# A change to a kernel

A Trainium2 kernel in raw Bass. Each change is traced through the code before it is run; then its result is given, and at the end why.

## The inputs

From the reference program:

~~~python
kernel_name = 'mk_early_fusion_d1_tok_img768_r4_0cab35'
~~~

The reference program's inputs, by name, type and shape:

~~~text
x: float32 [4, 3, 96, 96]
txt: float32 [4, 512, 192]
L0_tok_W: float32 [192, 768]
L0_tok_b: float32 [192]
L0_tok_class_token: float32 [1, 192]
L0_tok_pos_embedding: float32 [37, 192]
L0_attn_w_qkv: float32 [192, 576]
L0_attn_b_qkv: float32 [576]
L0_attn_w_out: float32 [192, 192]
L0_attn_b_out: float32 [192]
L0_attn_w_mem: float32 [192, 192]
L0_attn_b_mem: float32 [192]
L0_attn_memory: float32 [1, 64, 192]
L0_ffn_router_w: float32 [8, 192]
L0_ffn_w1: float32 [8, 192, 768]
L0_ffn_w2: float32 [8, 768, 192]
~~~

## The kernel

This version passes the check below. Parts that the changes do not touch are left out, as marked.

~~~python
from contextlib import ExitStack
import concourse.bass as bass
from concourse import mybir
from concourse.alu_op_type import AluOpType as ALU
F32 = mybir.dt.float32
BF16 = mybir.dt.bfloat16
U32 = mybir.dt.uint32
I32 = mybir.dt.int32
F32R = mybir.dt.float32r
ACT = mybir.ActivationFunctionType
AX = mybir.AxisListType.X
P = 128
B = 4
D = 192
DL = D - P
H, HD = 12, 16
NPATCH = 36
NIMG = NPATCH + 1
NTXT = 512
T = NIMG + NTXT
TT = 5
NT = B * TT
# ... lines 23 to 25 left out
GH = 4
G = H // GH
# ... lines 28 to 32 left out
QC = 183
NC = T // QC
VW = 32
NE, DFF, TOPK = 8, 768, 2
FC = DFF // P
SLOT_TILES = (B * T * TOPK + NE * (P - 1)) // P
EXP_TILES = (B * T + P - 1) // P
# ... lines 40 to 46 stand in the diff
R = 3
PB = 4
C_ID, C_TRI, C_ONE = 0, P, 2 * P
C_PREF = 3 * P
C_TAU = C_PREF + NE
C_K = C_TAU + SLOT_TILES
# ... lines 53 to 69 stand in the diff
        "rstd": 2.0, "ln2": 0.3, "ln2T": 0.3, "router": 0.4, "whi": 2.0, "wload": 0.5}
LAG = 0.21
MODE = 0.11
# ... lines 73 to 84 left out
def needs(s):
    kind, i = s[0], s[1]
    batch = G * NC * TT
# ... lines 88 to 114 left out
    if kind == "value":
        return [("exp", i)] + ([("keep", i // TT - 1)] if i % TT == 0 and i else [])
    if kind == "keep":
        b = i // (G * NC)
# ... lines 119 to 126 stand in the diff
    if kind == "ln2":
        return [("rstd", i // TT)]
    return [(before[kind], i)] if kind in before else []
class Clocks:
# ... lines 131 to 133 left out
        self.at = {("refined", 0): 0.0}
    def on(self, engine, cost, ready=0.0):
        self.now[engine] = max(self.now[engine], ready) + cost
        return self.now[engine]
    def ready(self, s):
        when = 0.0
        for k in needs(s):
            if k not in self.at:
                return None
            if not (s[0] == "score" and k[0] == "value"):
                when = max(when, self.at[k])
        return when
    def idle(self, s):
        when, i = self.ready(s), s[1]
# ... lines 148 to 155 left out
    def issue(self, s):
        kind, i, at, on = s[0], s[1], self.at, self.on
        when, end, done = self.ready(s), None, None
# ... lines 159 to 174 left out
        elif kind in ("ln1", "ln2"):
# ... lines 176 to 178 left out
        elif kind in ("xT", "attT", "ln2T"):
# ... lines 180 to 182 left out
        elif kind in ("qk", "v"):
# ... lines 184 to 213 left out
        elif kind == "rstd":
            at[s] = on("DVE", 0.9, on("ACT", 3.2, on("DVE", 0.25)))
# ... lines 216 to 224 stand in the diff
def plan():
    front = lambda b: [("ln1", b * TT), ("ln1", b * TT + 1), ("xT", b * TT)] + [s for t in range(TT + 1) for s in (
# ... lines 227 to 231 left out
    merge = lambda b: [s for t in range(TT + 2) for s in (
# ... lines 233 to 235 left out
    gate = lambda b: [("rstd", b)] + [s for t in range(TT + 2) for s in (
# ... lines 237 to 239 left out
    units, NG = TT * NC, B * G
    scores, values, images, maxes, rest, loads, weights = streams = [[] for _ in range(7)]
    def spread(stream, stages, start, end):
        cost = [WORK.get(s[0], 0.1) for s in stages]
        done = 0.0
        for s, c in zip(stages, cost):
            stream.append((start + (end - start) * (done + c / 2) / sum(cost), s))
            done += c
# ... lines 248 to 255 left out
    spread(images, [s for b in range(1, B) for s in [("img", b)] + [("moments", b * TT + t) for t in range(TT)]] +
           [("first", 1)], -20.0, -12.0)
# ... lines 258 to 262 left out
    for b in range(B):
        at = b * G * units
        if b + 1 < B:
            spread(rest, front(b + 1), at, at + units * (1 + PHASE) - LEAD)
# ... lines 267 to 278 stand in the diff
        due = min(x for x, _, _ in first)
        choice = [(clocks.idle(s) + PULL * (x - due), x, n, s) for x, n, s in first
                  if x <= due + AHEAD and clocks.idle(s) is not None]
        _, _, n, s = min(choice)
# ... lines 283 to 291 stand in the diff
        "maxT": "A", "norm": "D", "attT": "A", "proj": "D", "ln2T": "A", "router": "D", "rank": "DD"}
def ring_plan():
    place, drains, count = {}, [], {"A": 0, "D": 0}
    for s in [("mem",), ("img", 0), ("memT",)] + ORDER + [("rank",)]:
        for part, who in enumerate(JOBS.get(s[0], "")):
# ... lines 297 to 301 left out
def build(nc, a, out):
    ctx = ExitStack()
    sb = lambda name, shape, dt=F32: ctx.enter_context(nc.sbuf_tensor(name, shape, dt))
    sem = lambda name: ctx.enter_context(nc.semaphore(name))
    with ctx:
        cst = sb("cst", [P, C_N])
        ident, tri, ones = cst[:, C_ID:C_ID + P], cst[:, C_TRI:C_TRI + P], cst[:, C_ONE:C_ONE + P]
        identb = sb("identb", [P, P], BF16)
# ... lines 310 to 316 stand in the diff
        xl = ctx.enter_context(top("xl", [P, 2, 2 * P], F32R))
        yb = ctx.enter_context(top("yb", [P, 2, D]))
        hg = ctx.enter_context(top("hg", [P, 2, DFF]))
        hTh = ctx.enter_context(top("hTh", [P, 2, DFF], F32R))
        hTl = ctx.enter_context(top("hTl", [P, 2, DFF], F32R))
# ... lines 322 to 346 left out
        oh = sb("oh", [P, 2, NT, NE])
        w8 = sb("w8", [P, NT, NE])
        w8b = sb("w8b", [P, NT, NE])
        posn = sb("posn", [P, NT, NE])
        both = sb("both", [P, NT, NE])
        m12 = sb("m12", [P, 2, NT])
# ... lines 353 to 371 stand in the diff
        row1 = sb("row1", [P, SLOT_TILES])
# ... lines 373 to 379 stand in the diff
            for sl in range(2):
                qst.append(asb(f"qst{sl}", [P, H, T], BF16))
                kst.append(asb(f"kst{sl}", [P, H, KEYS], BF16))
                val.append(asb(f"val{sl}", [P, 6, H, VW]))
                if sl == 0:
                    qk = asb("qk", [P, 2, 2 * D])
# ... lines 386 to 403 stand in the diff
        ring = [rings[:, i, :] for i in range(R)]
        swap = nc.dram_tensor("parts_transposed", (B, 2 * D, 3, KEYS), BF16, kind="Internal").ap()
# ... lines 406 to 412 stand in the diff
        s_dr = {"A": sem("s_drain_act"), "D": sem("s_drain_dve")}
        s_chain = sem("s_chain")
        s_achain = sem("s_achain")
        s_const = sem("s_const")
        s_var, s_r0 = sem("s_var"), sem("s_r0")
        s_xn = sem("s_xn")
# ... lines 419 to 422 left out
        s_swap = sem("s_swap_stored")
        s_load = [sem(f"s_stacked_group{j}") for j in range(G)]
        s_neg = sem("s_neg")
        s_mrow = sem("s_mrow")
        s_moff = sem("s_moff")
        s_score, s_exp, s_value, s_keep = sem("s_score"), sem("s_exp"), sem("s_value"), sem("s_keep")
        s_att = sem("s_att")
        s_ln2 = sem("s_ln2")
        s_shift, s_p = sem("s_shift"), sem("s_p")
# ... lines 432 to 438 stand in the diff
        s_mx, s_mxT = sem("s_slot_xT_ps"), sem("s_slot_xT")
        s_h, s_g, s_hTp = sem("s_hidden"), sem("s_gelu"), sem("s_hiddenT_ps")
        s_hThi, s_hT = sem("s_hiddenT_high"), sem("s_hiddenT")
        s_y, s_ysum, s_ysb = sem("s_y"), sem("s_y_sum"), sem("s_y_sbuf")
        s_acc = sem("s_accumulated")
        W = DFF // 2
        N_CONST = 14
        def bank(key):
            return ring[PLACE[key] % R]
        def job_free(eng, key):
            k = PLACE[key] - R
            if k >= 0:
                who, n = DRAINS[k]
                eng.wait_ge(s_dr[who], n)
        def job_done(eng, key):
            eng.wait_ge(s_ring, PLACE[key] + 1)
# ... lines 455 to 460 stand in the diff
        @block.sync
        def _(sp):
            sp.dma_start(cst[:], a["cst"]).then_inc(ld_cst, 16)
            def load(dst, src, done):
                sp.dma_start(dst[0][:], a[src][0:P, :]).then_inc(done, 16)
                sp.dma_start(dst[1][:], a[src][P:P + dst[1].shape[0], :]).then_inc(done, 16)
# ... lines 467 to 485 left out
            for s in ORDER:
# ... lines 487 to 509 left out
                elif s[0] == "ln2":
# ... lines 511 to 514 left out
                    sp.wait_ge(s_ln2, i + 1)
                    sp.dma_start(out[r:r + n, :], h_all[0:n, i, :]).then_inc(s_hst, 16)
                    sp.dma_start(xrow[r:r + n, 0:D], xn[0:n, i, :]).then_inc(s_xst, 16)
# ... lines 518 to 533 stand in the diff
                (v[:], 0.0), (v[:, 0:TT - 1, :, HD:HD + 1], 1.0),
                (v[0:NIMG, TT - 1:TT, :, HD:HD + 1], 1.0), (v[MEM:P, TT:TT + 1, :, HD:HD + 1], 1.0))] + [
                     (xT[1][DL:DL + 1, :, :], 1.0), (qk[0:MEM, 0, 0:D], 0.0), (mv[:], 1.0), (mx[:], 0.0),
                     (mt[:], 0.0), (logit[:], 0.0)]
            for k, (dst, v) in enumerate(fills):
                pool.memset(dst, v).then_inc(s_const, 1)
                pool.wait_ge(s_const, k + 1)
            steps = [0]
            def link(ins):
# ... lines 543 to 548 stand in the diff
                    _, i, step = s
                    n = rows_of(i % TT)
                    high, middle, low = (qkp[0:n, i % 2, part, :] for part in range(3))
# ... lines 552 to 556 left out
                    else:
                        link(pool.tensor_copy(middle, rest[0:n, :]))
                        link(pool.tensor_tensor(low, rest[0:n, :], middle, ALU.subtract))
# ... lines 560 to 597 stand in the diff
                pool.wait_ge(s_ysb, i + 1)
                if i == 0:
                    pool.wait_ge(s_hst, 16 * (NT + 1))
# ... lines 601 to 607 left out
        def _(act):
# ... lines 609 to 642 left out
            for s in ORDER:
# ... lines 644 to 681 left out
                elif kind == "score":
                    n = s[1]
                    act.wait_ge(s_score, n + 1)
                    if n >= PB:
                        act.wait_ge(s_value, n - PB + 1)
                    act.activation(pr[:, n % PB], psS[:, n % 2, :, 0:2 * QC], ACT.Exp, scale=HD ** -0.5).then_inc(s_exp, 1)
                elif kind == "keep":
                    c = s[1]
                    g, q = divmod(c, NC)
                    b = g // G
# ... lines 692 to 698 stand in the diff
                    act.activation(w8b[:], w8[:], ACT.Exp).then_inc(s_p, 1)
# ... lines 700 to 721 stand in the diff
                act.wait_ge(s_h, i + 1)
                act.wait_ge(s_hTp, i - 1) if not isinstance(i, int) or i >= 2 else None
                act.activation(hg[:, cur, :].rearrange("p (a f) -> p a f", a=2), psS[:, cur, :, 0:W], ACT.Gelu_apprx_tanh).then_inc(s_g, 1)
            def high(i, cur):
                act.wait_ge(s_hTp, i + 1)
                act.wait_ge(s_y, i - 1) if not isinstance(i, int) or i >= 2 else None
                for half in range(2):
                    act.activation(hTh[:, cur, half * W:(half + 1) * W], ring[1 + half][:, 0:W], ACT.Copy).then_inc(s_hThi, 1)
            def result(i, cur):
                act.wait_ge(s_ysum, i + 1)
                act.wait_ge(s_acc, 16 * i - 16) if not isinstance(i, int) or i >= 2 else None
# ... lines 733 to 738 stand in the diff
                    gelu(i + 1, 1 - cur)
# ... lines 740 to 749 left out
        def _(pe):
# ... lines 751 to 784 left out
            for s in ORDER:
# ... lines 786 to 854 left out
                elif kind == "value":
# ... lines 856 to 873 left out
                    ins.then_inc(s_value, 1)
                elif kind == "norm":
                    l = s[2]
                    if t == 0:
                        pe.wait_ge(s_keep, (b + 1) * G * NC)
# ... lines 879 to 885 stand in the diff
                    job_free(pe, s + (0,))
                    transpose2(bank(s + (0,)), att[0:n, i % 2, :], n).then_inc(s_ring, 1)
                elif kind == "proj":
                    drained(pe, ("attT", i, 0))
                    job_free(pe, s + (0,))
                    group(bank(s + (0,))[0:n, 0:D], [(xT[k][:, i % 2, 0:n], wout[k][:]) for k in range(2)]).then_inc(s_ring, 1)
                elif kind == "ln2T":
                    pe.wait_ge(s_ln2, i + 1)
                    job_free(pe, s + (0,))
                    transpose2(bank(s + (0,)), xn[0:n, i, :], n).then_inc(s_ring, 1)
                elif kind == "router":
                    drained(pe, ("ln2T", i, 0))
                    job_free(pe, s + (0,))
# ... lines 899 to 913 stand in the diff
                return pe.value_load(tex[0:1, bass.ds(i, 1)], min_val=0, max_val=NE - 1)
            def slot_T(i, cur, pair, down_next=False):
                pe.wait_ge(s_mxT, 1) if isinstance(i, int) and i == 1 else None
                pe.wait_ge(s_x[cur], 16 * (pair + 1))
                pe.transpose(ring[0][:, 0:P], mx_in[:, cur, 0:P], ident)
                if down_next:
                    pe.wait_ge(s_hT, 2 * i - 3)
# ... lines 921 to 932 stand in the diff
                for c in range(FC):
                    ins = pe.transpose(ring[1 + c // 3][:, (c % 3) * P:(c % 3 + 1) * P], hg[:, cur, c * P:(c + 1) * P], ident)
                ins.then_inc(s_hTp, 1)
            def down(i, cur, e):
# ... lines 937 to 950 stand in the diff
            up(0, 0, load_expert(0))
# ... lines 952 to 957 stand in the diff
                    e, e2 = load_expert(i), load_expert(i + 2)
                    slot_T(i + 2, u, pair + 1, True)
# ... lines 960 to 969 left out
        def _(dve):
            steps = [0]
            def link(ins):
                steps[0] += 1
                ins.then_inc(s_chain, 1)
                dve.wait_ge(s_chain, steps[0])
# ... lines 976 to 1080 left out
                    dve.tensor_tensor(prod[0:n, l], src[:, :, :, 0:HD], r, ALU.mult).then_inc(s_dr["D"], 1)
# ... lines 1082 to 1091 left out
                    dve.tensor_tensor(h_all[0:n, i, :], bank(s + (0,))[0:n, 0:D], h_all[0:n, i, :], ALU.add).then_inc(s_dr["D"], 1)
# ... lines 1093 to 1102 left out
                    dve.tensor_copy(logit[0:n, i, :], bank(s + (0,))[0:n, 0:NE]).then_inc(s_dr["D"], 1)
            drained(dve, ("router", NT - 1, 0))
            wide = lambda x: x.rearrange("p (i o) -> p i o", o=1).to_broadcast([P, NT, NE])
            pref = cst[:, C_PREF:C_PREF + NE].rearrange("p (o e) -> p o e", o=1).to_broadcast([P, NT, NE])
            work = logit
            for c in range(2):
# ... lines 1109 to 1114 left out
                if c == 0:
                    link(dve.tensor_scalar(w8b[:], oh[:, 0], -3.0e38, None, ALU.mult))
# ... lines 1117 to 1202 stand in the diff
                dve.tensor_copy(xh[:, cur, :], ring[0][:, 0:2 * P]).then_inc(s_xh, 1)
                dve.wait_ge(s_xh, i + 1)
                dve.tensor_tensor(xl[:, cur, :], ring[0][:, 0:2 * P], xh[:, cur, :], ALU.subtract).then_inc(s_mxT, 1)
            def low(i, cur):
                for half in range(2):
                    cols = slice(half * W, (half + 1) * W)
# ... lines 1209 to 1211 left out
            def total(i, cur):
# ... lines 1213 to 1232 left out
def kernel(x, txt, L0_tok_W, L0_tok_b, L0_tok_class_token, L0_tok_pos_embedding, L0_attn_w_qkv, L0_attn_b_qkv,
# ... lines 1234 to 1243 left out
    patchT = np.zeros((PC, P, B, NIMG), x.dtype)
    patchT[:, :, :, 1:] = pt.reshape(PC, P, B, NPATCH)
# ... lines 1246 to 1255 stand in the diff
    cst[0, C_SEL] = 1
    cst[1, C_SEL + 1:C_SEL + NIMG] = 1
# ... lines 1258 to 1266 stand in the diff
    mem = f(L0_attn_memory)[0]
    arrays = {
# ... lines 1269 to 1284 left out
    ins, aps = {}, {}
# ... lines 1286 to 1293 left out
~~~

## The check

Each version is built for the chip and then run in the instruction-level simulator with its race detector on. The run must end, and the outputs must be finite and agree with the reference within bounds. A version can fail by a data race, a semaphore race, a deadlock, NaN or inf, wrong values, a read of memory that it has not written, or a refusal by the build. The simulator fills memory that was never written with NaN and refuses most reads of bytes that still belong to an earlier tile.

## Change 1, to the kernel above

~~~diff
--- before.py
+++ after.py
@@ -40,7 +40,8 @@
 EPS = 1e-5
 NROWS = B * T + P
 HOTS = 10
-SW = 1536
+STEP = 1.5 * P * 2.0 ** 23
+SW = 1152
 Q_PARTS, K_PARTS = (0, 0, 0, 1, 1, 2), (0, 1, 2, 0, 1, 0)
 QKC = 2 * D // P
 CHUNKS_OF = ((0, 2), (2, 3))
@@ -53,17 +54,18 @@
 C_VALID = C_K + EXP_TILES
 C_SEL = C_VALID + NT
 C_ROW = C_SEL + NIMG
-C_EMPTY = C_ROW + NT
+C_EMPTY = C_ROW + 2 * NT
 C_COL = C_EMPTY + 1
 C_N = C_COL + P
 def rows_of(t):
     return P if t < TT - 1 else NIMG
-def weight_chunks():
-    cuts = lambda n: [(c, min(SW, n - c)) for c in range(0, n, SW)]
-    return [(w, c, n) for w, total in (("w1a", NE * DFF), ("w1b", NE * DFF), ("w2", NE * FC * D))
-            for c, n in cuts(total)]
-CHUNKS = weight_chunks()
-EARLY = 4
+WEIGHTS = ("w1a", "w1b", "w2")
+CHUNKS = [(e, w) for e in range(NE) for w in WEIGHTS]
+A_HIGH, A_LOW, B_BOTH, W2 = 0, DFF, 2 * DFF, 3 * DFF
+EW = W2 + FC * 2 * D
+EARLY = 11
+BEFORE = 15
+EARLY_DFF = 3 * 3
 LEAD = 16
 PHASE = 0.42
 WORK = {"xT": 0.3, "qk": 1.3, "v": 0.7, "split": 0.75, "stack": 0.5, "max": 0.8, "norm": 0.8, "attT": 0.3, "proj": 1.4,
@@ -119,8 +121,10 @@
         return [("value", i * TT + TT - 1)] + ([("att", (b - 1) * TT - 1)] if b >= 2 else [])
     if kind == "norm":
         return [("keep", (i // TT + 1) * G * NC - 1)] + ([("turned", i - 2)] if i >= 2 and s[2] else [])
-    if kind == "whi" and i == 0:
-        return [("value", (B - 1) * batch - 1), ("load", B - 1, G - 1)]
+    if kind == "wload":
+        return [("value", (B - 1) * batch - 1), ("load", B - 1, G - 1)] + ([("att", (B - 1) * TT - 1)] if i >= EARLY_DFF else [])
+    if kind == "whi":
+        return [("landed", i)]
     before = {"attT": "att", "proj": "attT", "ln2": "rstd", "ln2T": "ln2", "router": "ln2T"}
     if kind == "rstd":
         return [("proj", i * TT + TT - 1)]
@@ -216,9 +220,9 @@
         elif kind == "router":
             done = on("DVE", 0.2, end)
         elif kind == "whi":
-            on("ACT", 1.46)
+            on("ACT", (0.81, 1.62, 1.15)[i % 3], when)
         elif kind == "wload":
-            on("SP", 0.5)
+            at[("landed", i)] = on("SP", 0.5, when) + 5.0
         if done is not None and span(s) is not None and kind not in ("score", "value"):
             self.free[slot] = done
         at.setdefault(s, when)
@@ -267,12 +271,10 @@
             loads += [(at + units * (1 + PHASE) - LEAD + 3.0 * j, ("load", b + 1, j)) for j in range(G)]
         if b > 0:
             spread(rest, merge(b - 1) + gate(b - 1), at + (units * (1 + PHASE) - LEAD if b + 1 < B else 0), at + G * units)
-    w = list(range(EARLY))
-    early = [("wload", k) for k in w[:2]]
-    for k in w:
-        early += [("whi", k)] + ([("wload", k + 2)] if k + 2 in w else [])
-    early += [("wload", EARLY), ("wload", EARLY + 1)]
-    spread(weights, early, (NG - G) * units + 1, NG * units)
+    early = [("wload", k) for k in range(EARLY_DFF)] + [("whi", k) for k in range(EARLY_DFF)]
+    spread(weights, early, (NG - G) * units + 1, (NG - 1) * units)
+    spread(weights, [("wload", k) for k in range(EARLY_DFF, EARLY)] + [("whi", k) for k in range(EARLY_DFF, EARLY)],
+           (NG - 1) * units, NG * units - 4)
     order, clocks, head = [], Clocks(), [0] * len(streams)
     while any(h < len(x) for h, x in zip(head, streams)):
         first = [(x[h][0], n, x[h][1]) for n, (h, x) in enumerate(zip(head, streams)) if h < len(x)]
@@ -283,9 +285,8 @@
         clocks.issue(s)
         order.append(s)
         head[n] += 1
-    late = [[("whi", k)] + ([("wload", k + 2)] if k + 2 < len(CHUNKS) else []) for k in range(EARLY, len(CHUNKS))]
-    order += sum(late[0:2], []) + merge(B - 1) + sum(late[2:4], []) + gate(B - 1)
-    order += sum(late[4:5], []) + [("gates",)] + sum(late[5:], [])
+    order += merge(B - 1) + gate(B - 1) + [("gates",)] + [("wload", k) for k in range(EARLY, len(CHUNKS))]
+    order += [("whi", k) for k in range(EARLY, len(CHUNKS))]
     return order
 ORDER = plan()
 JOBS = {"img": "D", "mem": "AA", "memT": "AA", "xT": "A", "qk": "A", "v": "A", "stack": "A", "max": "D",
@@ -310,7 +311,8 @@
         top = lambda name, shape, dt=F32: nc.sbuf_tensor(name, shape, dt, side="right")
         with top("rows", [P, 2, NT, D]) as rows:
             h_all, xn = rows[:, 0], rows[:, 1]
-        with top("hot", [P, 2, HOTS, P], F32R) as hot, top("sel", [P, 2, HOTS, 3, SLOT_TILES], F32R) as sel:
+        with (top("first_slots", [P, 3 * 2 * 2 * P]), top("hot", [P, 2 * NT, P], BF16) as hot,
+              top("at", [P, 2 * NT, SLOT_TILES], BF16) as at, top("sel", [P, 2, HOTS, 3, SLOT_TILES], BF16) as sel):
             pass
         mx_in = ctx.enter_context(top("mx_in", [P, 2, 2 * P]))
         xh = ctx.enter_context(top("xh", [P, 2, 2 * P], F32R))
@@ -353,19 +355,23 @@
         dd = sb("dd", [P, NT])
         gsum = sb("gsum", [P, NT])
         gw = sb("gw", [P, 2, NT])
-        pre = sb("pre", [P, 2, NT + 1, NE])
+        upto = sb("upto", [P, NE, NT])
+        keep = sb("keep", [P, NE, NT])
+        one8 = sb("one8", [P, NE])
+        colb = sb("colb", [P, P], BF16)
+        taub = sb("taub", [P, SLOT_TILES], BF16)
+        rowb = sb("rowb", [P, NT, 2], BF16)
+        picked = sb("picked", [P, 2, NT, NE])
         cmp = sb("cmp", [P, NE, EXP_TILES])
         nt_e = sb("nt_e", [P, NE])
-        end = sb("end", [P, 2, NE])
+        end = sb("end", [P, NE])
         base = sb("base", [P, NE])
         slotf = sb("slotf", [P, 2, NT])
-        slot = sb("slot", [P, 2, NT], I32)
-        within_i = sb("within_i", [P, 2, NT], I32)
-        tile_i = sb("tile_i", [P, 2, NT], I32)
-        within = sb("within", [P, 2, NT])
-        tile = sb("tile", [P, 2, NT])
-        weights = sb("weights", [P, 2, NT, 3], F32R)
-        at = sb("at", [P, HOTS, SLOT_TILES])
+        near = sb("near", [P, 2, NT])
+        within = sb("within", [P, 2, NT], BF16)
+        tile = sb("tile", [P, 2, NT], BF16)
+        gparts = sb("gparts", [P, 2, NT, 3], BF16)
+        grest = sb("grest", [P, 2, 2, NT])
         tcmp = sb("tcmp", [P, SLOT_TILES, NE])
         texf = sb("texf", [P, SLOT_TILES])
         tex = sb("tex", [P, SLOT_TILES], I32)
@@ -373,7 +379,7 @@
         rowf = sb("rowf", [P, SLOT_TILES])
         row = sb("row", [P, SLOT_TILES], U32)
         gate_of = sb("gate_of", [P, SLOT_TILES])
-        stage = sb("stage", [P, 2, SW])
+        stage = sb("stage", [P, 2, SW], F32R)
         with ExitStack() as attention:
             asb = lambda name, shape, dt=F32: attention.enter_context(nc.sbuf_tensor(name, shape, dt))
             qst, kst, val = [], [], []
@@ -386,18 +392,17 @@
                     qkp = asb("qk_parts", [P, 2, 3, 2 * D], BF16)
                     rest = asb("rest", [P, 2 * D])
                     partsT = asb("partsT", [P, QKC, 3, KEYS], BF16)
+                    oT = [asb("oT0", [P, G, 2, T])]
             mx = asb("mx", [P, 2, TT, GH])
             mt = asb("mt", [P, 2, TT, GH, 2])
             mp = asb("mp", [P, 2, TT, GH, 4], BF16)
             mrow = asb("mrow", [MROW + 8, T], BF16)
             pr = asb("pr", [P, PB, 2, 2 * QC])
-            oT = asb("oT", [P, 2, G, 2, T])
+            oT.append(asb("oT1", [P, G, 2, T]))
             rec = asb("rec", [P, 2, G, GH])
             prod = asb("prod", [P, 2, G, GH, HD])
             att = asb("att", [P, 2, D])
-        w1a = [sb("w1a_high", [P, NE * DFF], F32R), sb("w1a_low", [P, NE * DFF], F32R)]
-        w1b = sb("w1b", [P, NE * DFF], F32R)
-        w2 = sb("w2", [P, NE * FC, 2, D], F32R)
+        wts = sb("wts", [P, NE, EW], F32R)
         psS = ctx.enter_context(nc.psum_tensor("psS", [P, 2, 2, 512], F32))
         psO = ctx.enter_context(nc.psum_tensor("psO", [P, 512], F32))
         rings = ctx.enter_context(nc.psum_tensor("rings", [P, R, 512], F32))
@@ -406,7 +411,8 @@
         xrow = nc.dram_tensor("normalised", (NROWS, 2 * P), F32, kind="Internal").ap()
         ld_cst, ld_img, ld_first, ld_txt, ld_qkv, ld_mem, ld_out = (sem(n) for n in (
             "ld_cst", "ld_img", "ld_first_txt", "ld_txt", "ld_qkv", "ld_mem", "ld_out"))
-        ld_w = [sem("ld_weights_even"), sem("ld_weights_odd")]
+        ld_w = [sem(f"ld_weights_up{e}") for e in range(NE)]
+        ld_w2 = [sem(f"ld_weights_down{e}") for e in range(NE)]
         s_whi, s_wlo = sem("s_weights_high"), sem("s_weights_low")
         s_hst, s_xst = sem("s_residual_stored"), sem("s_normalised_stored")
         s_ring = sem("s_ring")
@@ -432,7 +438,7 @@
         s_hot = sem("s_hot")
         s_onehot = sem("s_onehot")
         s_list = sem("s_list")
-        s_route = sem("s_route")
+        s_route, s_gates = sem("s_route"), sem("s_gates")
         s_half = sem("s_y_half")
         s_xh = sem("s_slot_xT_high")
         s_x = [sem("s_slot_x_even"), sem("s_slot_x_odd")]
@@ -455,6 +461,12 @@
         def drained(eng, key):
             who, n = DRAINS[PLACE[key]]
             eng.wait_ge(s_dr[who], n)
+        def expert_part(k):
+            e, w = CHUNKS[k]
+            blocks = wts[:, e, W2:EW].rearrange("p (x l d) -> p x l d", l=2, d=D)
+            return {"w1a": (wts[:, e, A_HIGH:A_HIGH + DFF], wts[:, e, A_LOW:A_LOW + DFF]),
+                    "w1b": (wts[0:DL, e, B_BOTH:W2], wts[DL:P, e, B_BOTH:W2]),
+                    "w2": (blocks[:, :, 0, :], blocks[:, :, 1, :])}[w]
         def split_done(eng, i, step):
             eng.wait_ge(*((s_split, 2 * i + step + 1) if i < TT else (s_split_pool, 2 * (i - TT) + step + 1)))
         block = ctx.enter_context(nc.Block())
@@ -518,16 +530,26 @@
                     sp.dma_start(xrow[r:r + n, D:2 * P], xn[0:n, i, P:D]).then_inc(s_xst, 16)
                 elif s[0] == "wload":
                     k = s[1]
-                    w, c, n = CHUNKS[k]
-                    if k >= 2:
-                        sp.wait_ge(s_wlo, k - 1)
+                    e, w = CHUNKS[k]
+                    if k == 0:
+                        sp.wait_ge(s_value, (B - 1) * G * NC * TT)
+                        split_done(sp, NT - 1, 1)
+                        sp.wait_ge(s_swap, 16 * B)
+                    elif k == EARLY_DFF:
+                        sp.wait_ge(s_att, (B - 1) * TT)
+                    elif k == EARLY:
+                        sp.wait_ge(s_value, B * G * NC * TT)
+                    elif k == 3 * (NE - 2) + 2:
+                        job_done(sp, ("attT", NT - 1, 0))
+                    raw = expert_part(k)
                     if w == "w1b":
-                        for half in range(2):
-                            sp.dma_start(stage[half * DL:(half + 1) * DL, k % 2, 0:n],
-                                         a["w1"][P:D, c:c + n]).then_inc(ld_w[k % 2], 16)
+                        for dst in raw:
+                            sp.dma_start(dst.bitcast(F32), a["w1"][P:D, e * DFF:(e + 1) * DFF]).then_inc(ld_w[e], 16)
+                    elif w == "w1a":
+                        sp.dma_start(raw[1].bitcast(F32), a["w1"][0:P, e * DFF:(e + 1) * DFF]).then_inc(ld_w[e], 16)
                     else:
-                        src = a["w1"][0:P, c:c + n] if w == "w1a" else a["w2"][:, c:c + n]
-                        sp.dma_start(stage[:, k % 2, 0:n], src).then_inc(ld_w[k % 2], 16)
+                        sp.dma_start(raw[1].bitcast(F32), a["w2"][:, e * FC * D:(e + 1) * FC * D].rearrange(
+                            "p (x d) -> p x d", d=D)).then_inc(ld_w2[e], 16)
         @block.gpsimd
         def _(pool):
             fills = [f for v in val for f in (
@@ -543,6 +565,18 @@
                 steps[0] += 1
                 ins.then_inc(s_pchain, 1)
                 pool.wait_ge(s_pchain, steps[0])
+            def low_part(k):
+                e, w = CHUNKS[k]
+                high, low = expert_part(k)
+                pool.wait_ge(s_whi, k + 1)
+                if w == "w1b":
+                    high = stage[DL:P, e % 2, 0:DFF]
+                for x in range(3):
+                    part = slice(x * DFF // 3, (x + 1) * DFF // 3) if w != "w2" else slice(x * FC // 3, (x + 1) * FC // 3)
+                    at_part = (slice(None), part) if w != "w2" else (slice(None), part, slice(None))
+                    ins = pool.tensor_tensor(low[at_part], low[at_part].bitcast(F32), high[at_part], ALU.subtract)
+                ins.then_inc(s_wlo, 1)
+                pool.wait_ge(s_wlo, k + 1)
             split_done(pool, TT - 1, 1)
             for s in ORDER:
                 if s[0] == "split" and s[1] >= TT:
@@ -560,38 +594,25 @@
                     pool.sem_inc(s_split_pool, 1)
                 elif s[0] == "whi":
                     k = s[1]
-                    w, c, n = CHUNKS[k]
-                    pool.wait_ge(s_whi, k + 1)
-                    if w == "w2":
-                        blocks = n // D
-                        cuts = [blocks * x // 3 for x in range(4)]
-                        for x0, x1 in zip(cuts, cuts[1:]):
-                            block = w2[:, c // D + x0:c // D + x1]
-                            ins = pool.tensor_tensor(block[:, :, 1, :],
-                                                     stage[:, k % 2, x0 * D:x1 * D].rearrange("p (x d) -> p x d", d=D),
-                                                     block[:, :, 0, :], ALU.subtract)
-                    else:
-                        for x in range(0, n, n // 3):
-                            cols = slice(c + x, c + x + n // 3)
-                            if w == "w1b":
-                                ins = pool.tensor_tensor(w1b[DL:P, cols], stage[DL:P, k % 2, x:x + n // 3], w1b[DL:P, cols],
-                                                         ALU.subtract)
-                            else:
-                                ins = pool.tensor_tensor(w1a[1][:, cols], stage[:, k % 2, x:x + n // 3], w1a[0][:, cols],
-                                                         ALU.subtract)
-                    ins.then_inc(s_wlo, 1)
-                    pool.wait_ge(s_wlo, k + 1)
+                    if k < BEFORE:
+                        low_part(k)
             def gather(i):
                 pool.indirect_dma_start(
                     out=mx_in[:, i % 2, :], out_offset=None, in_=xrow,
                     in_offset=bass.IndirectOffsetOnAxis(ap=row[:, i:i + 1], axis=0)).then_inc(s_x[i % 2], 16)
             pool.wait_ge(s_xst, 16 * (2 * NT + 1))
             pool.wait_ge(s_route, 1)
-            for i in range(4):
-                if i >= 2:
-                    pool.wait_ge(s_mx, i - 1)
+            for i in range(2):
                 gather(i)
+            for i in range(2):
+                pool.wait_ge(s_x[i], 16)
+            for k in range(BEFORE, len(CHUNKS)):
+                low_part(k)
             for i in range(SLOT_TILES):
+                if i == 0:
+                    for x in (2, 3):
+                        pool.wait_ge(s_mx, x - 1)
+                        gather(x)
                 if i + 4 < SLOT_TILES:
                     pool.wait_ge(s_mx, i + 3)
                     gather(i + 4)
@@ -692,7 +713,7 @@
                     act.wait_ge(s_value, (c + 1) * TT)
                     if b >= 2:
                         act.wait_ge(s_att, (b - 1) * TT)
-                    act.activation(oT[:, b % 2, g % G, :, q * QC:(q + 1) * QC],
+                    act.activation(oT[b % 2][:, g % G, :, q * QC:(q + 1) * QC],
                                    psO[:, 0:2 * QC].rearrange("p (l q) -> p l q", l=2), ACT.Copy).then_inc(s_keep, 1)
                 elif kind == "gates":
                     act.wait_ge(s_shift, 2)
@@ -700,22 +721,19 @@
                     act.activation(gw[:, 1, :], dd[:], ACT.Exp).then_inc(s_p, 1)
                 elif kind == "whi":
                     k = s[1]
-                    w, c, n = CHUNKS[k]
-                    act.wait_ge(ld_w[k % 2], 16 * sum(2 if CHUNKS[x][0] == "w1b" else 1 for x in range(k % 2, k + 1, 2)))
-                    if k == 0:
-                        act.wait_ge(s_value, (B - 1) * G * NC * TT)
-                        split_done(act, NT - 1, 1)
-                        act.wait_ge(s_swap, 16 * B)
-                    elif k == EARLY:
-                        act.wait_ge(s_value, B * G * NC * TT)
-                    elif k == len(CHUNKS) - 2:
-                        job_done(act, ("attT", NT - 1, 0))
-                    if w == "w2":
-                        act.activation(w2[:, c // D:(c + n) // D, 0, :],
-                                       stage[:, k % 2, 0:n].rearrange("p (x d) -> p x d", d=D), ACT.Copy).then_inc(s_whi, 1)
+                    e, w = CHUNKS[k]
+                    high, low = expert_part(k)
+                    if w == "w1a":
+                        act.wait_ge(ld_w[e], 16 * 3)
+                    elif w == "w2":
+                        act.wait_ge(ld_w2[e], 16)
+                    if w == "w1b":
+                        if e >= 2:
+                            act.wait_ge(s_wlo, 3 * (e - 2) + 2)
+                        act.activation(stage[DL:P, e % 2, 0:DFF], low.bitcast(F32), ACT.Copy)
+                        act.activation(high, high.bitcast(F32), ACT.Copy).then_inc(s_whi, 1)
                     else:
-                        dst = w1a[0] if w == "w1a" else w1b
-                        act.activation(dst[:, c:c + n], stage[:, k % 2, 0:n], ACT.Copy).then_inc(s_whi, 1)
+                        act.activation(high, low.bitcast(F32), ACT.Copy).then_inc(s_whi, 1)
                 elif kind == "rstd":
                     power(s[1] * TT, (s[1] + 1) * TT, s[1] + 3)
             def gelu(i, cur):
@@ -733,6 +751,8 @@
                 act.activation(yb[:, cur, :], ysum[:, cur, :], ACT.Copy, scale=gate_of[:, bass.ds(i, 1)]).then_inc(s_ysb, 1)
             def item(i, cur):
                 high(i, cur)
+                if isinstance(i, int) and i == 1:
+                    act.wait_ge(s_gates, 1)
                 if not isinstance(i, int) or i >= 1:
                     result(i - 1, 1 - cur)
                 if not isinstance(i, int) or i + 1 < SLOT_TILES:
@@ -879,7 +899,7 @@
                     job_free(pe, s + (0,))
                     for g in range(G):
                         ins = pe.transpose(bank(s + (0,))[0:n, g * P:(g + 1) * P],
-                                           oT[:, b % 2, g, l, t * P:t * P + n], ident)
+                                           oT[b % 2][:, g, l, t * P:t * P + n], ident)
                     ins.then_inc(s_ring, 1)
                 elif kind == "attT":
                     pe.wait_ge(s_att, i + 1)
@@ -899,15 +919,23 @@
                     group(bank(s + (0,))[0:n, 0:NE],
                           [(xT[0][:, i % 2, 0:n], wr[0][:]), (xT[1][0:DL, i % 2, 0:n], wr[1][:])]).then_inc(s_ring, 1)
             pe.wait_ge(s_hot, 1)
-            for c, m in enumerate((tri, ones)):
+            for c, (m, counted) in enumerate(((tri, both[:]), (ones, both[:].rearrange("p i e -> p e i")))):
                 job_free(pe, ("rank", c))
-                pe.matmul(bank(("rank", c))[:, 0:NT * NE], m, both[:].rearrange("p i e -> p (i e)"),
-                          start=True, stop=True).then_inc(s_ring, 1)
+                dst = bank(("rank", c))[:, 0:NT * NE].rearrange("p (x y) -> p x y", y=(NE, NT)[c])
+                pe.matmul(dst, m, counted, start=True, stop=True).then_inc(s_ring, 1)
             pe.wait_ge(s_keep, B * G * NC)
             for q in range(2 * NT // HOTS):
                 pe.wait_ge(s_onehot, q + 1)
                 for j in range(HOTS):
-                    ins = pe.matmul(psO[:, 0:3 * SLOT_TILES], hot[:, q % 2, j, :], sel[:, q % 2, j].rearrange("p c t -> p (c t)"),
+                    for x in range(2):
+                        ins = pe.matmul(psO[:, 0:SLOT_TILES], hot[:, q * HOTS + j, :], sel[:, q % 2, j, x, :],
+                                        start=(q + j + x == 0), stop=(q == 2 * NT // HOTS - 1 and j == HOTS - 1 and x == 1))
+                ins.then_inc(s_list, 1)
+            for q in range(2 * NT // HOTS):
+                pe.wait_ge(s_onehot, 2 * NT // HOTS + q + 1)
+                for j in range(HOTS):
+                    ins = pe.matmul(psO[:, SLOT_TILES:4 * SLOT_TILES], hot[:, q * HOTS + j, :],
+                                    sel[:, q % 2, j].rearrange("p c t -> p (c t)"),
                                     start=(q + j == 0), stop=(q == 2 * NT // HOTS - 1 and j == HOTS - 1))
                 ins.then_inc(s_list, 1)
             def load_expert(i):
@@ -921,12 +949,13 @@
                 pe.transpose(ring[0][:, P:2 * P], mx_in[:, cur, P:2 * P], ident).then_inc(s_mx, 1)
             def up(i, cur, e):
                 pe.wait_ge(s_mxT, i + 1)
+                pe.wait_ge(s_wlo, 3 * e + 3)
+                part = lambda off: wts[:, bass.ds(e, 1), off:off + W].rearrange("p o n -> p (o n)")
                 for half in range(2):
-                    cols = bass.ds(e * DFF + half * W, W)
+                    a_high, a_low, b_both = (part(x + half * W) for x in (A_HIGH, A_LOW, B_BOTH))
                     ins = group(psS[:, cur, half, 0:W],
-                                [(xh[:, cur, 0:P], w1a[0][:, cols]), (xl[:, cur, 0:P], w1a[0][:, cols]),
-                                 (xh[:, cur, 0:P], w1a[1][:, cols]),
-                                 (xh[:, cur, P:2 * P], w1b[:, cols]), (xl[:, cur, P:2 * P], w1b[:, cols])])
+                                [(xh[:, cur, 0:P], a_high), (xl[:, cur, 0:P], a_high), (xh[:, cur, 0:P], a_low),
+                                 (xh[:, cur, P:2 * P], b_both), (xl[:, cur, P:2 * P], b_both)])
                 ins.then_inc(s_h, 1)
             def hidden_T(i, cur):
                 pe.wait_ge(s_g, i + 1)
@@ -937,14 +966,13 @@
                 for c in range(FC):
                     if c == FC // 2:
                         pe.wait_ge(s_hT, 2 * i + 2)
-                    block, rows_c = bass.ds(e * FC + c, 1), slice(c * P, (c + 1) * P)
-                    wide = (psO[:, 0:2 * D], hTh[:, cur, rows_c], w2[:, block].rearrange("p x l d -> p (x l d)"))
-                    narrow = (psO[:, 0:D], hTl[:, cur, rows_c], w2[:, block, 0, :].rearrange("p x d -> p (x d)"))
+                    rows_c, w0 = slice(c * P, (c + 1) * P), W2 + c * 2 * D
+                    wide = (psO[:, 0:2 * D], hTh[:, cur, rows_c], wts[:, bass.ds(e, 1), w0:w0 + 2 * D].rearrange("p o n -> p (o n)"))
+                    narrow = (psO[:, 0:D], hTl[:, cur, rows_c], wts[:, bass.ds(e, 1), w0:w0 + D].rearrange("p o n -> p (o n)"))
                     for x in ((wide, narrow) if c == 0 else (narrow, wide)):
                         ins = pe.matmul(*x, start=(c == 0 and x is wide), stop=(c == FC - 1 and x is wide))
                 ins.then_inc(s_y, 1)
             pe.wait_ge(s_route, 1)
-            pe.wait_ge(s_wlo, len(CHUNKS))
             for c in range(2):
                 drained(pe, ("rank", c))
             slot_T(0, 0, 0)
@@ -952,6 +980,7 @@
             slot_T(1, 1, 0)
             hidden_T(0, 0)
             up(1, 1, load_expert(1))
+            pe.wait_ge(s_gates, 1)
             with pe.Fori(0, SLOT_TILES // 2 - 1) as pair:
                 for u in range(2):
                     i = 2 * pair + u
@@ -1117,86 +1146,85 @@
                     link(dve.tensor_tensor(posn[:], logit[:], w8b[:], ALU.add))
                     work = posn
             valid = cst[:, C_VALID:C_VALID + NT]
-            for c in range(2):
-                link(dve.tensor_tensor(oh[:, c], oh[:, c], wide(valid), ALU.mult))
+            pair = lambda x: x.rearrange("p (c i e) -> p c i e", c=1, e=NE).to_broadcast([P, 2, NT, NE])
+            link(dve.tensor_tensor(oh[:], oh[:], valid.rearrange("p (c i e) -> p c i e", c=1, e=1).to_broadcast([P, 2, NT, NE]), ALU.mult))
             dve.tensor_tensor(both[:], oh[:, 0], oh[:, 1], ALU.add).then_inc(s_hot, 1)
             dve.tensor_tensor(w8[:], logit[:], wide(m12[:, 0, :]), ALU.subtract).then_inc(s_shift, 1)
             dve.tensor_tensor(dd[:], m12[:, 1, :], m12[:, 0, :], ALU.subtract).then_inc(s_shift, 1)
+            dve.memset(one8[:], 1.0).then_inc(s_chain, 1)
+            steps[0] += 1
+            link(dve.memset(keep[:], 1.0))
+            dve.memset(keep[:, :, 0:1], 0.0).then_inc(s_chain, 1)
+            dve.tensor_copy(colb[:], cst[:, C_COL:C_COL + P]).then_inc(s_chain, 1)
+            dve.tensor_copy(taub[:], cst[:, C_TAU:C_TAU + SLOT_TILES]).then_inc(s_chain, 1)
+            steps[0] += 3
+            link(dve.tensor_copy(rowb[:].rearrange("p i w -> p (i w)"), cst[:, C_ROW:C_ROW + 2 * NT]))
             job_done(dve, ("rank", 0))
             job_done(dve, ("rank", 1))
             rank = bank(("rank", 0))[:, 0:NT * NE].rearrange("p (i e) -> p i e", e=NE)
-            total = bank(("rank", 1))[:, 0:NT * NE].rearrange("p (i e) -> p i e", e=NE)
-            link(dve.memset(pre[:, :, 0:1, :], 0.0))
-            link(dve.tensor_copy(pre[:, 0, 1:NT + 1, :], total))
-            cur, step = 0, 1
-            while step < NT:
-                dve.tensor_copy(pre[:, 1 - cur, 1:1 + step, :], pre[:, cur, 1:1 + step, :]).then_inc(s_chain, 1)
-                steps[0] += 1
-                link(dve.tensor_tensor(pre[:, 1 - cur, 1 + step:NT + 1, :], pre[:, cur, 1 + step:NT + 1, :],
-                                       pre[:, cur, 1:NT + 1 - step, :], ALU.add))
-                cur, step = 1 - cur, 2 * step
-            count = pre[:, cur, NT:NT + 1, :].rearrange("p o e -> p e o").to_broadcast([P, NE, EXP_TILES])
+            link(dve.tensor_tensor_scan(upto[:].rearrange("p e i -> p (e i)"), keep[:].rearrange("p e i -> p (e i)"),
+                                        bank(("rank", 1))[:, 0:NT * NE], 0.0, ALU.mult, ALU.add))
+            link(dve.tensor_tensor(posn[:], rank, upto[:].rearrange("p e i -> p i e"), ALU.add))
+            count = upto[:, :, NT - 1:NT].to_broadcast([P, NE, EXP_TILES])
             kk = cst[:, C_K:C_K + EXP_TILES].rearrange("p (o k) -> p o k", o=1).to_broadcast([P, NE, EXP_TILES])
             link(dve.tensor_tensor(cmp[:], count, kk, ALU.is_gt))
             link(dve.tensor_reduce(nt_e[:], cmp[:], AX, ALU.add))
-            link(dve.tensor_copy(end[:, 0, :], nt_e[:]))
-            u, step = 0, 1
-            while step < NE:
-                dve.tensor_copy(end[:, 1 - u, 0:step], end[:, u, 0:step]).then_inc(s_chain, 1)
+            link(dve.tensor_tensor_scan(end[:], one8[:], nt_e[:], 0.0, ALU.mult, ALU.add))
+            link(dve.tensor_tensor(base[:], end[:], nt_e[:], ALU.subtract))
+            link(dve.scalar_tensor_tensor(out=posn[:], in0=base[:].rearrange("p (o e) -> p o e", o=1).to_broadcast([P, NT, NE]),
+                                          scalar=float(P), in1=posn[:], op0=ALU.mult, op1=ALU.add))
+            link(dve.tensor_tensor(picked[:], oh[:], pair(posn[:].rearrange("p i e -> p (i e)")), ALU.mult))
+            link(dve.tensor_reduce(slotf[:], picked[:], AX, ALU.add))
+            link(dve.tensor_scalar(near[:], slotf[:], 0.5 - P / 2, STEP, ALU.add, ALU.add))
+            link(dve.tensor_scalar(tile[:], near[:], -STEP, None, ALU.add))
+            link(dve.scalar_tensor_tensor(out=within[:], in0=near[:], scalar=-STEP, in1=slotf[:], op0=ALU.add, op1=ALU.subtract))
+            dve.wait_ge(s_hst, 16 * (NT + 1))
+            dve.wait_ge(s_xst, 16 * (2 * NT + 1))
+            for q in range(2 * NT // HOTS):
+                c, i = divmod(q * HOTS, NT)
+                cols = slice(q * HOTS, (q + 1) * HOTS)
+                column = lambda x, n: x[:, c, i:i + HOTS].rearrange("p (j o) -> p j o", o=1).to_broadcast([P, HOTS, n])
+                along = lambda x, n: x[:].rearrange("p (o s) -> p o s", o=1).to_broadcast([P, HOTS, n])
+                dve.tensor_tensor(hot[:, cols], along(colb, P), column(within, P), ALU.is_equal).then_inc(s_chain, 1)
                 steps[0] += 1
-                link(dve.tensor_tensor(end[:, 1 - u, step:NE], end[:, u, step:NE], end[:, u, 0:NE - step], ALU.add))
-                u, step = 1 - u, 2 * step
-            link(dve.tensor_tensor(base[:], end[:, u, :], nt_e[:], ALU.subtract))
-            link(dve.tensor_scalar(base[:], base[:], float(P), None, ALU.mult))
-            link(dve.tensor_tensor(posn[:], rank, pre[:, cur, 0:NT, :], ALU.add))
-            link(dve.tensor_tensor(posn[:], posn[:], base[:].rearrange("p (o e) -> p o e", o=1).to_broadcast([P, NT, NE]), ALU.add))
-            for c in range(2):
-                link(dve.tensor_tensor(both[:], oh[:, c], posn[:], ALU.mult))
-                link(dve.tensor_reduce(slotf[:, c, :], both[:], AX, ALU.add))
-            link(dve.tensor_copy(slot[:], slotf[:]))
-            tau = cst[:, C_TAU:C_TAU + SLOT_TILES].rearrange("p (t o) -> p t o", o=1).to_broadcast([P, SLOT_TILES, NE])
-            ends = end[:, u, :].rearrange("p (o e) -> p o e", o=1).to_broadcast([P, SLOT_TILES, NE])
-            link(dve.tensor_tensor(tcmp[:], tau, ends, ALU.is_ge))
-            link(dve.tensor_reduce(texf[:], tcmp[:], AX, ALU.add))
-            link(dve.tensor_scalar(texf[:], texf[:], float(NE - 1), None, ALU.min))
-            link(dve.tensor_copy(tex[:], texf[:]))
-            dve.sem_inc(s_dr["D"], 2)
-            link(dve.tensor_scalar(within_i[:], slot[:], P - 1, None, ALU.bitwise_and))
-            link(dve.tensor_scalar(tile_i[:], slot[:], P.bit_length() - 1, None, ALU.logical_shift_right))
-            link(dve.tensor_copy(within[:], within_i[:]))
-            link(dve.tensor_copy(tile[:], tile_i[:]))
+                link(dve.tensor_tensor(at[:, cols], along(taub, SLOT_TILES), column(tile, SLOT_TILES), ALU.is_equal))
+                if q >= 2:
+                    dve.wait_ge(s_list, q - 1)
+                x = at[:, cols].rearrange("p j (o t) -> p j o t", o=1).to_broadcast([P, HOTS, 2, SLOT_TILES])
+                y = rowb[:, i:i + HOTS].rearrange("p j (w o) -> p j w o", o=1).to_broadcast([P, HOTS, 2, SLOT_TILES])
+                dve.tensor_tensor(sel[:, q % 2, :, 0:2], x, y, ALU.mult).then_inc(s_onehot, 1)
+            taus = cst[:, C_TAU:C_TAU + SLOT_TILES].rearrange("p (t o) -> p t o", o=1).to_broadcast([P, SLOT_TILES, NE])
+            link(dve.tensor_scalar(base[:], end[:], float(P), None, ALU.mult))
+            ends = base[:].rearrange("p (o e) -> p o e", o=1).to_broadcast([P, SLOT_TILES, NE])
             dve.wait_ge(s_p, 2)
             link(dve.tensor_reduce(gsum[:], w8b[:], AX, ALU.add))
             link(dve.reciprocal(gw[:, 0, :], gsum[:]))
             link(dve.tensor_tensor(gw[:, 1, :], gw[:, 1, :], gw[:, 0, :], ALU.mult))
-            for c in range(2):
-                weight = weights[:, c].rearrange("p i w -> p w i")
-                link(dve.tensor_tensor(gw[:, c, :], gw[:, c, :], valid, ALU.mult))
-                dve.tensor_copy(weight[:, 0, :], cst[:, C_ROW:C_ROW + NT])
-                link(dve.tensor_copy(weight[:, 1, :], gw[:, c, :]))
-                link(dve.tensor_tensor(weight[:, 2, :], gw[:, c, :], weight[:, 1, :], ALU.subtract))
-            dve.wait_ge(s_hst, 16 * (NT + 1))
-            dve.wait_ge(s_xst, 16 * (2 * NT + 1))
+            link(dve.tensor_tensor(gw[:], gw[:], valid.rearrange("p (c i) -> p c i", c=1).to_broadcast([P, 2, NT]), ALU.mult))
+            link(dve.tensor_copy(gparts[:, :, :, 0], gw[:]))
+            link(dve.tensor_tensor(grest[:, 0], gw[:], gparts[:, :, :, 0], ALU.subtract))
+            link(dve.tensor_copy(gparts[:, :, :, 1], grest[:, 0]))
+            link(dve.tensor_tensor(gparts[:, :, :, 2], grest[:, 0], gparts[:, :, :, 1], ALU.subtract))
+            dve.wait_ge(s_list, 2 * NT // HOTS)
+            link(dve.tensor_scalar(row1[:], psO[:, 0:SLOT_TILES], 0.0, cst[:, C_EMPTY:C_EMPTY + 1], ALU.is_equal, ALU.mult))
+            link(dve.scalar_tensor_tensor(out=rowf[:], in0=psO[:, 0:SLOT_TILES], scalar=-1.0, in1=row1[:], op0=ALU.add, op1=ALU.add))
+            dve.tensor_copy(row[:], rowf[:]).then_inc(s_route, 1)
+            link(dve.tensor_tensor(tcmp[:], taus, ends, ALU.is_ge))
+            link(dve.tensor_reduce(texf[:], tcmp[:], AX, ALU.add))
+            link(dve.tensor_scalar(texf[:], texf[:], float(NE - 1), None, ALU.min))
+            dve.tensor_copy(tex[:], texf[:]).then_inc(s_dr["D"], 2)
             for q in range(2 * NT // HOTS):
                 c, i = divmod(q * HOTS, NT)
-                if q >= 2:
-                    dve.wait_ge(s_list, q - 1)
-                column = lambda x, n: x[:, c, i:i + HOTS].rearrange("p (j o) -> p j o", o=1).to_broadcast([P, HOTS, n])
-                col = cst[:, C_COL:C_COL + P].rearrange("p (o s) -> p o s", o=1).to_broadcast([P, HOTS, P])
-                dve.tensor_tensor(hot[:, q % 2], col, column(within, P), ALU.is_equal)
-                taus = cst[:, C_TAU:C_TAU + SLOT_TILES].rearrange("p (o t) -> p o t", o=1).to_broadcast([P, HOTS, SLOT_TILES])
-                link(dve.tensor_tensor(at[:], taus, column(tile, SLOT_TILES), ALU.is_equal))
-                x = at[:].rearrange("p j (o t) -> p j o t", o=1).to_broadcast([P, HOTS, 3, SLOT_TILES])
-                y = weights[:, c, i:i + HOTS].rearrange("p j (w o) -> p j w o", o=1).to_broadcast([P, HOTS, 3, SLOT_TILES])
-                link(dve.tensor_tensor(sel[:, q % 2], x, y, ALU.mult))
-                dve.sem_inc(s_onehot, 1)
-            dve.wait_ge(s_list, 2 * NT // HOTS)
-            link(dve.tensor_copy(gate_of[:], psO[:, 2 * SLOT_TILES:3 * SLOT_TILES]))
-            link(dve.tensor_tensor(gate_of[:], psO[:, SLOT_TILES:2 * SLOT_TILES], gate_of[:], ALU.add))
-            link(dve.tensor_scalar(row1[:], psO[:, 0:SLOT_TILES], 0.0, cst[:, C_EMPTY:C_EMPTY + 1], ALU.is_equal, ALU.mult))
-            link(dve.scalar_tensor_tensor(out=rowf[:], in0=psO[:, 0:SLOT_TILES], scalar=-1.0, in1=row1[:], op0=ALU.add, op1=ALU.add))
-            link(dve.tensor_copy(row[:], rowf[:]))
-            dve.sem_inc(s_route, 1)
+                dve.wait_ge(s_list, 2 * NT // HOTS + q - 1) if q >= 2 else None
+                x = at[:, q * HOTS:(q + 1) * HOTS].rearrange("p j (o t) -> p j o t", o=1).to_broadcast([P, HOTS, 3, SLOT_TILES])
+                y = gparts[:, c, i:i + HOTS].rearrange("p j (w o) -> p j w o", o=1).to_broadcast([P, HOTS, 3, SLOT_TILES])
+                dve.tensor_tensor(sel[:, q % 2], x, y, ALU.mult).then_inc(s_onehot, 1)
+            dve.wait_ge(s_list, 2 * (2 * NT // HOTS))
+            gate_ps = lambda w: psO[:, (w + 1) * SLOT_TILES:(w + 2) * SLOT_TILES]
+            link(dve.tensor_copy(gate_of[:], gate_ps(2)))
+            for w in (1, 0):
+                link(dve.tensor_tensor(gate_of[:], gate_ps(w), gate_of[:], ALU.add))
+            dve.sem_inc(s_gates, 1)
             def slot_T(i, cur):
                 dve.wait_ge(s_mx, i + 1)
                 dve.wait_ge(s_h, i - 1) if not isinstance(i, int) or i >= 2 else None
@@ -1246,10 +1274,10 @@
     with_row = lambda w, row: np.concatenate([w, row.reshape(1, -1)], 0)
     cst = np.zeros((P, C_N), np.float32)
     cst[:, C_ID:C_ID + P] = np.eye(P)
-    cst[:, C_TRI:C_TRI + P] = np.triu(np.ones((P, P)), 1)
+    cst[:, C_TRI:C_TRI + P] = np.triu(np.ones((P, P)), 1) - 1
     cst[:, C_ONE:C_ONE + P] = 1
     cst[:, C_PREF:C_PREF + NE] = NE - np.arange(NE)
-    cst[:, C_TAU:C_TAU + SLOT_TILES] = np.arange(SLOT_TILES)
+    cst[:, C_TAU:C_TAU + SLOT_TILES] = P * np.arange(SLOT_TILES)
     cst[:, C_K:C_K + EXP_TILES] = P * np.arange(EXP_TILES)
     for i in range(NT):
         cst[0:rows_of(i % TT), C_VALID + i] = 1
@@ -1258,9 +1286,11 @@
     for i in range(NT):
         b, t = divmod(i, TT)
         r = np.arange(rows_of(t))
-        cst[r, C_ROW + i] = b * T + (NIMG + t * P if t < TT - 1 else 0) + r + 1
+        row = b * T + (NIMG + t * P if t < TT - 1 else 0) + r + 1
+        cst[r, C_ROW + 2 * i] = row // 256 * 256
+        cst[r, C_ROW + 2 * i + 1] = row % 256
     cst[:, C_EMPTY] = B * T + np.arange(P) + 1
-    cst[:, C_COL:C_COL + P] = np.arange(P)
+    cst[:, C_COL:C_COL + P] = -np.arange(P)
     koff = np.zeros((KM - KQ, KEYS), np.float32)
     koff[0:2, 0:KEYS - MEM] = 1
     koff[2:4, KEYS - MEM:KEYS] = 1
~~~

### Trace

1. Hunks in order.
   - Constants: STEP, SW=1152, `C_ROW` doubled, CHUNKS as (expert, part), EARLY=11, BEFORE=15.
   - Planner: new needs and order for `wload`/`whi`.
   - SBUF: `first_slots`, bf16 `hot`/`at`/`sel`, `upto`, `keep`, `gparts`; `oT` split in two; one `wts` tensor.
   - Semaphores: `ld_w`/`ld_w2` per expert, and `s_gates`.
   - SP loads, Pool `low_part` and gathers, ACT `whi`, and the s_gates wait in ACT's `item`.
   - PE: rank, two list groups in psO, `up` and `down`.
   - DVE: routing rewritten.
   - Host: tri-1, tau times 128, row split.

2. Sizes. SLOT_TILES = (4392+1016)//128 = 42, NT = 20, HOTS = 10, so there are four q trips. EW = 2304+2304 = 4608 floats, 18432 B per expert and 147456 B for eight. The old weights took 49152+24576+73728 = 147456 B, the same. `stage` shrinks by 3072 B and the small tensors nearly cancel.

3. Rank arithmetic. `np.triu(...,1) - 1` gives 0 for p<m and -1 for p>=m, so the rank is minus the count from m on. `upto` is an inclusive scan over tiles, reset by `keep[:, :, 0:1]` = 0 at each expert. The sum is the exclusive prefix plus the count below m, as needed. The c=1 matmul writes (e i) with y=NT, matching the scan's read order. The scan has one PSUM input, which is legal. `count` reads column NT-1, the total.

4. Slot split. STEP = 1.5*2^30, where an fp32 ulp is 128. For slot 128k+w, adding -63.5 leaves w-63.5, within ±63.5, so the result rounds to 128k without ties. `tile` = 128k and `within` = -w. `colb` holds -col and `taub` holds up to 5248 = 41*128; all are exact in bf16. The row parts are at most 2048 in multiples of 256 and at most 255, exact too. Invalid rows land in slot 0 with row parts 0 and gate 0, adding nothing. The gates go through three bf16 parts and are summed again. The VectorE computes in fp32 inside, as the Trainium skill's VectorE page states.

5. Chain counts. `one8` increments s_chain with steps+1, then `link` waits for both. Three bare increments with steps+3 precede the `rowb` link, which waits for all four. In the q loop `hot` adds one and the `at` link waits for both before `sel` reads. The counts close.

6. Does psO collide between the row group and the gate group? PE's first group writes columns 0:42 and increments s_list to 4. DVE waits 4, reads `row1` and `rowf` through links, and only later increments s_onehot to 5. PE's second group waits for 5. Its start clears bits of the bank, not data, and rows are already read. For `sel`, first loop q=2 waits s_list 1 and q=3 waits 2; second loop q=2 waits 5 and q=3 waits 6. Each names the reader of that slot. Gates are read after s_list 8; `down` comes after `pe.wait_ge(s_gates, 1)`. No overlap remains.

7. Right-side overlay. `first_slots` is 1536 floats = 6144 B; `mx_in`, `xh` and `xl` are 2048 B each, 6144 B together. So a gather begun at s_route, while PE still reads `hot`/`sel`, does not touch them. hot+at+sel = 10240+3360+5040 = 18640 B lie over yb, hg, hTh, hTl (19968 B). `hg` is first written after s_h, which PE raises after both list groups. `yb` waits s_gates. The `rows` data below all this is protected by the s_hst and s_xst waits before the first `hot`.

8. Do early weight loads hit live attention buffers? Slot-0 buffers through `partsT` take 31608 + 42*KEYS bytes. Experts 0 to 2 end at 55296, so `oT0` stays clear when KEYS is at least 564. KEYS = 549+MEM is suggested by the key layout; MEM is left out, but `v[MEM:P]` is a memset starting at partition MEM, which fits 64. Even at 32, `oT0` starts at 56010. SP at k=0 waits for batch 2's values, the last split and all swap stores. Those are the old ACT waits, moved ahead of the DMA that now writes directly. The left-out constant is the only soft spot here.

9. Later loads. k=9 waits s_att 15, so `oT0` of batch 2 has been read; k=9 and 10 end at 64512, inside `oT0`. k=11 waits for all values, covering slot 1 and `pr`. `oT1` starts near 123.5 KB. Expert 6's w1b ends at 119808 and its w2 is k=20, exactly where `job_done(sp, ("attT", NT - 1, 0))` stands. ACT and Pool writes follow ld_w, so they inherit the order.

10. Weight split. ACT's w1a waits 48 on ld_w[e]: one w1a load plus two w1b halves, all issued before `whi` in each batch of stages (0-8, then 9-10, then 11-23). w2 waits its own 16. ACT w1b for e=7 writes stage slot 1, last read by k=16, and waits s_wlo 17, correct. ACT's first copy carries no increment; the next one does, and the Trainium skill calls ScalarE's queue strict FIFO. Pool subtracts in place, 256 columns or 2 blocks per trip, on partitions 64:128 for both w1b operands.

11. Deadlock? Pool runs k<15, then waits s_route, gathers 0 and 1, then does k=15..23. ACT blocks at k=22 for s_wlo 17, but its `gates` stage comes earlier, so s_p and s_route do not need it. PE's `up` waits 3*e+3, at most 24, which Pool reaches before any s_mx wait. Gathers 2 and 3 wait s_mx 1 and 2, gather 4 waits 3. DVE raises s_gates before its slot loop. No cycle.

12. Early order in the planner. `whi` needs `landed`, set when `wload` is issued; the second stretch needs att 14, which the merge stream places before that stretch. SP does not block something it must itself issue first.

13. Increment form. `tensor_copy(tex[:], texf[:]).then_inc(s_dr["D"], 2)` replaces a `sem_inc` of 2. The two rank drains are both satisfied at once, the banks were read through links earlier, and `tex` is complete before `value_load`. The skill lists compute increments as 1, so a builder objection is a small remaining risk.

14. Host and dynamic reads. The `wts` slice at `bass.ds(e, 1)` gives W, 2D or D contiguous columns; `w2` blocks are (x l d), high then low, as `wide` and `narrow` expect. ACT's loop variables `high` and `low` are rebound by later defs before use.

15. Weighing. No certain fault appears. The riskiest new access is the direct DMA into `wts` over the attention buffers, closed by SP's waits at k = 0, 9, 11 and 20; second is the gather beside the gate lists, closed by `first_slots`. The forecast is a pass, with small residue in the left-out MEM and the increment of 2.

Verdict before the run: it passes the check (chance of passing: 80 in 100).

### Result

The version passed the check.

## Why change 1 passed

A near version failed with a data race:

~~~text
RaceCondition: Serialization hazard (Pool instruction with Q7 core 4 reading SBUF partitions 64-79 then Pool instruction with Q7 core 0 reading SBUF partitions 64-79): the earlier instruction completes at semaphore $164 >= 16 and engine Pool has only waited for $164 >= 0 when the current instruction issues; two Q7 cores both reading, or both writing, the same 16 SBUF partitions at the same time can corrupt data and hang the Pool engine (seen on trn2 hardware). Make the Pool engine wait for the earlier instruction's completion before it issues the current one.
Earlier instruction:
[cut]
~~~

From that version to this one:

~~~diff
--- before.py
+++ after.py
@@ -605,4 +605,6 @@
             for i in range(2):
                 gather(i)
+            for i in range(2):
+                pool.wait_ge(s_x[i], 16)
             for k in range(BEFORE, len(CHUNKS)):
                 low_part(k)
~~~

Change 1 makes Pool issue `gather(0)` and `gather(1)` before `for k in range(BEFORE, len(CHUNKS)): low_part(k)`. Before the change, every low part ran ahead of the gathers and ended in its own `pool.wait_ge(s_wlo, k + 1)`.

A gather takes its offsets from `row[:, i:i + 1]`, whose start is partition 0, so Q7 core 4 reads partitions 64-79. For k = 15 (w1a, expert 5) the operands also start at 0 and the cores match. For k = 16 (w1b, expert 5) the operands are slices `DL:P`, starting at 64, so core 0 reads partitions 64-79. Waiting for k = 15's `s_wlo` says nothing about the gathers' completion.

The near version lacks the two waits. Its message names core 4 then core 0 on partitions 64-79, with completion at `$164 >= 16` and Pool having waited for 0. That fits a gather, whose `.then_inc(s_x[i % 2], 16)` Pool had not awaited, followed likely by k = 16; the printed message does not give the pair. `pool.wait_ge(s_x[i], 16)` for both i closes it.

The rule comes from the message: two Q7 cores must not read the same 16 partitions at once, and Pool must wait for the earlier completion. The hazard is real on trn2.

The trace in hindsight. The pass was reached without its tightest risk. Step 11 says "gathers 0 and 1, then does k=15..23" and omits the `s_x` waits between them. Step 10 notes the w1b operands at 64:128 but not the core shift. Step 14 is half wrong: the printed ACT block rebinds `high` by `def high(i, cur)`, but shows no later `low` there; `def low(i, cur)` belongs to the DVE block. This is harmless.

Step 9's "`oT1` starts near 123.5 KB" is not shown by the print: the printed shapes give 80786 + 66*KEYS bytes before padding, 119132 at step 8's MEM of 32, which is below its own 119808. Unpadded, the closure needs KEYS of at least 592.

MEM and KEYS are left out, so steps 8 and 9 rest on a guess, as does step 12 on the merge order. The simulator pass settles that this layout, this order and step 13's increment of 2 were accepted.

To carry over. When Pool compute with operands starting at a partition other than 0 is moved behind gathers or other Pool instructions starting at 0, check that a wait or an explicit drain on Pool covers each earlier instruction's completion, because different Q7 cores may then touch the same 16 partitions.
